# A change to a kernel

A Trainium2 kernel in raw Bass. Each change is traced through the code before it is run; then its result is given, and at the end why.

## The inputs

From the reference program:

~~~python
kernel_name = 'mk_gnn_ffn_d2_gnn_r32_20dd61'
~~~

The reference program's inputs, by name, type and shape:

~~~text
x: float32 [3125, 256]
src: int32 [53125]
dst: int32 [53125]
edge_attr_4: float32 [53125, 4]
edge_attr_8: float32 [53125, 8]
node_vec1: float32 [3125, 1]
L0_gnn_eps: float32 [1]
L0_gnn_W1: float32 [256, 512]
L0_gnn_b1: float32 [512]
L0_gnn_W2: float32 [512, 256]
L0_gnn_b2: float32 [256]
L0_gnn_gamma: float32 [256]
L0_gnn_beta: float32 [256]
L0_ffn_gate_w: float32 [256, 16]
L0_ffn_gate_b: float32 [16]
L0_ffn_w1: float32 [16, 256, 512]
L0_ffn_b1: float32 [16, 512]
L0_ffn_w2: float32 [16, 512, 256]
L0_ffn_b2: float32 [16, 256]
L0_ffn_gamma: float32 [256]
L0_ffn_beta: float32 [256]
L1_gnn_sc_w0: float32 [64, 64]
L1_gnn_sc_w1: float32 [64, 64]
L1_gnn_lin1_w0: float32 [64, 64]
L1_gnn_lin1_w1: float32 [64, 64]
L1_gnn_fc_w1: float32 [8, 64]
L1_gnn_fc_w2: float32 [64, 256]
L1_gnn_lin2_w00: float32 [64, 64]
L1_gnn_lin2_w01: float32 [64, 64]
L1_gnn_lin2_w10: float32 [64, 64]
L1_gnn_lin2_w11: float32 [64, 64]
L1_ffn_W1: float32 [256, 1024]
L1_ffn_b1: float32 [1024]
L1_ffn_Wg: float32 [1024, 8]
L1_ffn_bg: float32 [8]
L1_ffn_Wd: float32 [8, 1024, 256]
L1_ffn_bd: float32 [8, 256]
~~~

## The kernel

This version passes the check below. Parts that the changes do not touch are left out, as marked.

~~~python
from contextlib import ExitStack
import math
import concourse.bass as bass
from concourse import mybir
N, D = 3125, 256
E = 53125
P = 125
T = N // P
G = 5
NG = T // G
W = G * P
CUTS = [(0, 313), (313, W)]
SPANS = [(0, 112), (112, P)]
EC = E // P
ER = 25
EG = EC // ER
REC = 16
TAIL = 256
KC = 2
SB = KC * 128
NB = -(-E // SB)
NPAIR = NB + T - 1
HALVES = [(0, 128), (128, NB - 128)]
LANES = 256
WREC = D + 4
TOK = 128
EPS = 1e-5
MAGIC = 12582912.0
VALS = 128 * 6 + 800
OFF = 128 * 6
MUL = 64
INV_MUL = 1.0 / math.sqrt(MUL)
SILU_NORM = 1.679
C_S, C_X = math.sin(math.pi / 8.0), math.cos(math.pi / 8.0)
F32, BF16, I32, U32 = mybir.dt.float32, mybir.dt.bfloat16, mybir.dt.int32, mybir.dt.uint32
ALU, ACT, AX = mybir.AluOpType, mybir.ActivationFunctionType, mybir.AxisListType
ds = bass.ds
GNN_B1, GNN_B2, GNN_GAMMA, GNN_BETA, FFN0_B1, FFN1_B1 = 0, 4, 6, 8, 10, 74
VEC_ROWS = 82
GIN_HID = 512
class Kept:
    pass
HR = 6
class Phase:
    spent = []
    def __init__(self, nc, name):
        self.nc, self.name, self.ctx, self.taken = nc, name, ExitStack(), []
    def __enter__(self):
        self.ctx.__enter__()
        return self
    def __exit__(self, *what):
        self.ctx.__exit__(*what)
        self.spent += self.taken
        if what[0] is None and len(self.spent) > 70:
            self.nc.clear_and_free_semaphores(list(self.spent))
            self.nc.all_engine_barrier()
            self.spent.clear()
    def sb(self, name, shape, dt=F32):
        return self.ctx.enter_context(self.nc.sbuf_tensor(f"{self.name}_{name}", shape, dt))
    def ps(self, name, shape, dt=F32):
        return self.ctx.enter_context(self.nc.psum_tensor(f"{self.name}_ps_{name}", shape, dt))
    def sem(self, name):
        self.taken.append(self.nc.alloc_semaphore(f"{self.name}_{name}"))
        return self.taken[-1]
    def sems(self, name, n):
        return [self.sem(f"{name}{j}") for j in range(n)]
def pass_on(eng, gate):
    eng.sem_inc(gate, 1)
class GroupNorm:
    def __init__(self, ph):
        self.stats, self.mv = ph.sb("ln_stats", [128, G, 6]), ph.sb("ln_mv", [128, G, 2])
        self.std, self.rstd = ph.sb("ln_std", [128, G]), ph.sb("ln_rstd", [128, G])
        self.stats_done, self.mv_done = ph.sem("ln_stats_done"), ph.sem("ln_mv_done")
        self.std_done, self.rstd_done = ph.sem("ln_std_done"), ph.sem("ln_rstd_done")
        self.out_done, self.gate = ph.sem("ln_out_done"), ph.sem("ln_gate")
def group_stats(dve, k, ln, i, first=False):
    for j in range(G):
        dve.bn_stats(ln.stats[0:P, j, :], row(k.x_sb, i * G + j)).then_inc(ln.stats_done, 1)
    dve.wait_ge(ln.stats_done, i * G + G)
    if not first:
        dve.wait_ge(ln.out_done, i * G)
    pass_on(dve, ln.gate)
    for j in range(G):
        dve.bn_aggr(ln.mv[0:P, j, :], ln.stats[0:P, j, :]).then_inc(ln.mv_done, 1)
def group_root(act, k, ln, i):
    act.wait_ge(ln.mv_done, i * G + G)
    act.activation(ln.std[0:P, :], ln.mv[0:P, :, 1], ACT.Sqrt, bias=k.eps5[0:P, 0:1]).then_inc(ln.std_done, 1)
def group_rstd(dve, ln, i):
    dve.wait_ge(ln.std_done, i + 1)
    dve.reciprocal(ln.rstd[0:P, :], ln.std[0:P, :]).then_inc(ln.rstd_done, 1)
    dve.wait_ge(ln.mv_done, i * G + G)
    dve.wait_ge(ln.rstd_done, i + 1)
def group_tile(dve, k, ln, i, j, target):
    dve.tensor_scalar(target, row(k.x_sb, i * G + j), ln.mv[0:P, j, 0:1], ln.rstd[0:P, j:j + 1],
                      ALU.subtract, ALU.mult).then_inc(ln.out_done, 1)
def row(buf, at, lo=0, hi=None, parts=P):
    return buf[0:parts, ds(at, 1), lo:hi].rearrange("p o d -> p (o d)")
def keep_busy(pe, k, to, n):
    for i in range(n):
        pe.matmul(to, k.ident[:, :], k.iota[:, 0:256], start=(i == 0), stop=(i == n - 1))
def prepare(nc, k):
    BG = T * EG
    CW = 17
    chunks = [(c, min(128, BG - c)) for c in range(0, BG, 128)]
    with Phase(nc, "prep") as ph:
        rows, iota_i = ph.sb("rows", [VEC_ROWS, 128]), ph.sb("iota_i", [128, LANES], I32)
        dst_i, src_i = ph.sb("dst_i", [128, EC], I32), ph.sb("src_i", [128, EC], I32)
        ends, ends_tail = ph.sb("ends", [128, EC, 2], I32), ph.sb("ends_tail", [128, 2, 2], I32)
        ea4, ea8, rec = ph.sb("ea4", [128, EC, 4]), ph.sb("ea8", [128, EC, 8]), ph.sb("rec", [128, EC, REC])
        tail = ph.sb("tail", [128, 2 * REC])
        dst_f, fall, falls = ph.sb("dst_f", [128, EC]), ph.sb("fall", [128, EC]), ph.sb("falls", [128, 1])
        unsorted_i = ph.sb("unsorted", [128, 1], I32)
        tile_f, tile_h = ph.sb("tile_f", [128, EC]), ph.sb("tile_h", [128, EC], BF16)
        marks = ph.sb("marks", [128, T * EC], BF16)
        less = marks[:, 0:(T - 1) * EC].rearrange("p (t c) -> p t c", c=EC)
        tile_start, lane = ph.sb("tile_start", [128, T + 1]), ph.sb("lane", [128, 2])
        onehot = marks[:, :].rearrange("p (r t g) -> p r t g", r=ER, t=T)
        cum = ph.sb("cum", [128, ER + 1, BG], BF16)
        base, sel = ph.sb("base", [128, BG]), ph.sb("sel", [128, 2, BG])
        totals, totals_b = ph.sb("totals", [128, len(chunks)]), ph.sb("totals_b", [128, len(chunks), 128])
        pos_f, pos_i = ph.sb("pos_f", [128, EG, ER]), ph.sb("pos_i", [128, EC], I32)
        row_st, idx_st = ph.sb("row_st", [128, G, REC]), ph.sb("idx_st", [128, G], I32)
        ends_st = ph.sb("ends_st", [128, G, 2], I32)
        ends_t = [ph.sb(f"ends_t{h}", [128, 128, KC, 2], I32) for h in range(2)]
        ends_f = [ph.sb(f"ends_f{h}", [128, 128, KC, 2]) for h in range(2)]
        at_b, before_b = ph.sb("at_b", [128, T + 1]), ph.sb("before_b", [128, T + 1])
        pairs_n, some = ph.sb("pairs_n", [128, T]), ph.sb("some", [128, T])
        pair_end, shift, dshift = ph.sb("pair_end", [128, 2, T]), ph.sb("shift", [128, T]), ph.sb("dshift", [128, T])
        cmp, col = ph.sb("cmp", [128, 2, T]), ph.sb("col", [128, 2, 2])
        wide = ph.sb("wide", [128, 2, 2, 128])
        tile_row, block_row = ph.sb("tile_row", [128, 256]), ph.sb("block_row", [128, 256])
        chosen = ph.sb("chosen", [128, 2, NPAIR])
        stats, mv = ph.sb("stats", [128, T, 6]), ph.sb("mv", [128, T, 2])
        std, rstd, x_shift = ph.sb("std", [128, T]), ph.sb("rstd", [128, T]), ph.sb("x_shift", [128, T])
        below = ph.sb("below", [128, VALS])
        ps_small = ph.ps("small", [128, 4])
        ps_count = ph.ps("count", [128, T - 1, CW])
        ps_tot = ph.ps("tot", [128, 128])
        ps_wide = ph.ps("wide", [128, 512])
        ps_block, blocks_ready = ph.ps("block", [128, KC, 256]), ph.sem("blocks_ready")
        ps_two = [ph.ps(f"two{f}", [128, KC, NPAIR]) for f in range(2)]
        dst_in, src_in, ea_in, x_in = ph.sem("dst_in"), ph.sem("src_in"), ph.sems("ea_in", 2), ph.sems("x_in", NG)
        loaded, ident_zero, ident_made, zeroed, consts, dst_made, next_found, tail_made, spare_zero = (
            ph.sem(x) for x in ("loaded", "ident_zero", "ident_made", "zeroed", "consts", "dst_made", "next_found", "tail_made", "spare_zero"))
        step, iota_made, eps_made, lane_sum, falls_made, falls_sum, flag_made, less_made, counted = (
            ph.sem(x) for x in ("step", "iota_made", "eps_made", "lane_sum", "falls_made", "falls_sum", "flag_made", "less_made", "counted"))
        ends_packed, fields, ends_stored, tail_stored = ph.sem("ends_packed"), ph.sem("fields"), ph.sem("ends_stored"), ph.sem("tail_stored")
        ends_in, ends_made = ph.sems("ends_in", 2), ph.sem("ends_made")
        wide_made, rows_ready, chosen_made, field_ready = (ph.sem(x) for x in ("wide_made", "rows_ready", "chosen_made", "field_ready"))
        stats_done, mv_done, std_done, rstd_done, shift_done, xn_made, stored = (
            ph.sem(x) for x in ("stats_done", "mv_done", "std_done", "rstd_done", "shift_done", "xn_made", "stored"))
        cols_ready, cols_made, below_made = ph.sem("cols_ready"), ph.sem("cols_made"), ph.sem("below_made")
        onehot_made, cum_step, cum_ready, tot_ready, totb_ready, base_ready, base_kept = (
            ph.sem(x) for x in ("onehot_made", "cum_step", "cum_ready", "tot_ready", "totb_ready", "base_ready", "base_kept"))
        rank_ready, rank_read, rank_step, staged, gate = (ph.sem(x) for x in ("rank_ready", "rank_read", "rank_step", "staged", "gate"))
        scattered = ph.sems("scattered", G)
        block = ph.ctx.enter_context(nc.Block())
        vec_loads = 6 + 5
        @block.sync
        def _(sp):
            for a, b in SPANS:
                sp.dma_start(dst_i[a:b, :], k.dst.rearrange("(p c) -> p c", p=P)[a:b, :]).then_inc(dst_in, 16)
            for i in range(NG):
                for a, b in SPANS:
                    sp.dma_start(k.x_sb[a:b, i * G:i * G + G, :], k.x.rearrange("(t p) d -> p t d", p=P)[a:b, i * G:i * G + G, :])\
                      .then_inc(x_in[i], 16)
            def vec(at, a):
                n = a.shape[-1] // 128 if len(a.shape) == 1 else a.shape[0] * a.shape[1] // 128
                src = a.rearrange("(r c) -> r c", c=128) if len(a.shape) == 1 else a.rearrange("e (r c) -> (e r) c", c=128)
                sp.dma_start(rows[at:at + n, :], src).then_inc(loaded, 16)
            for at, a in ((GNN_B1, k.L0_gnn_b1), (GNN_B2, k.L0_gnn_b2), (GNN_GAMMA, k.L0_gnn_gamma), (GNN_BETA, k.L0_gnn_beta),
                          (FFN0_B1, k.L0_ffn_b1), (FFN1_B1, k.L1_ffn_b1)):
                vec(at, a)
            for to, a in ((k.gate_b, k.L0_ffn_gate_b), (k.bg, k.L1_ffn_bg), (k.gamma, k.L0_ffn_gamma), (k.beta, k.L0_ffn_beta),
                          (k.eps, k.L0_gnn_eps)):
                sp.dma_start(to[:, :], a.partition_broadcast(128)).then_inc(loaded, 16)
            sp.wait_ge(flag_made, 1)
            unsorted = sp.value_load(unsorted_i[0:1, 0:1], min_val=0, max_val=E)
            with sp.If(unsorted == 0):
                sp.wait_ge(ends_packed, 2)
                for a, b in SPANS:
                    sp.dma_start(k.ends[0:E, :].rearrange("(p c) w -> p c w", p=P)[a:b, :, :], ends[a:b, :, :]).then_inc(ends_stored, 16)
                sp.wait_ge(fields, 2)
# ... lines 184 to 228 left out
        def _(pool):
            pool.memset(k.ident[:, :], 0.0).then_inc(ident_zero, 1)
            pool.iota(iota_i[:, :], pattern=[[1, LANES]], base=0, channel_multiplier=0).then_inc(consts, 1)
# ... lines 232 to 234 left out
            pool.affine_select(out=k.ident[:, :], in_=k.ident[:, :], compare_op=ALU.not_equal, fill=1.0, base=0,
# ... lines 236 to 272 left out
        def _(pe):
            pe.wait_ge(consts, 3)
            pe.wait_ge(iota_made, 1)
            for c in range(2):
                last = pe.matmul(ps_small[:, c:c + 1], k.iota[0:1, c * 128:(c + 1) * 128], k.onesf[0:1, 0:1], start=True, stop=True)
# ... lines 278 to 280 left out
            pe.matmul(ps_small[0:P - 1, 3:4], k.ident[0:P, 1:P], dst_f[0:P, 0:1], start=True, stop=True).then_inc(next_found, 1)
# ... lines 282 to 310 left out
            for q in range(2):
                for c in range(2):
                    at = q * 256 + c * 128
                    last = pe.matmul(ps_wide[:, at:at + 128], wide[:, q, c, :], k.ident[:, :], start=True, stop=True)
            last.then_inc(rows_ready, 1)
            pe.wait_ge(ends_made, 2)
            for h, (at, n) in enumerate(HALVES):
                for u in range(KC):
                    last = pe.matmul(ps_block[:, u, at:at + n], ends_f[h][0:n, :, u, 1], k.ident[0:n, 0:n], start=True, stop=True)
# ... lines 320 to 326 left out
            pe.transpose(ps_tot[:, 0:VEC_ROWS], rows[:, :], k.ident[0:VEC_ROWS, 0:VEC_ROWS]).then_inc(cols_ready, 1)
        @block.vector
        def _(dve):
# ... lines 330 to 336 left out
            dve.tensor_copy(k.iota[:, :], iota_i[:, :]).then_inc(iota_made, 1)
# ... lines 338 to 358 left out
            with dve.If(unsorted != 0):
# ... lines 360 to 367 left out
                for r in range(ER):
                    dve.tensor_tensor(onehot[0:P, r, :, :], view[:, r, :].unsqueeze(1).to_broadcast([P, T, EG]),
                                      k.iota[0:P, 0:T].unsqueeze(2).to_broadcast([P, T, EG]), ALU.is_equal).then_inc(onehot_made, 1)
# ... lines 371 to 450 left out
            for q in range(2):
                for c in range(2):
                    dve.tensor_copy(wide[:, q, c, :], col[:, q, c:c + 1].to_broadcast([128, 128])).then_inc(wide_made, 1)
# ... lines 454 to 482 left out
def sum_neighbours(nc, k, m):
    RING, OB, ZB, WB, RB = 32, 4, 3, 2, 6
# ... lines 485 to 487 left out
    QB = 4
    NW = NB // QB
    assert NW * QB == NB and NPAIR >= NB
    with Phase(nc, "sum") as ph:
# ... lines 492 to 497 left out
        wide = [ph.sb(f"wide{b}", [128, QB, KC, WREC]) for b in range(2)]
# ... lines 499 to 515 left out
        def _(sp):
# ... lines 517 to 530 left out
            for g in range(NW):
                sp.wait_ge(w_kept, QB * (g + 1))
                sp.dma_start(k.edge_w[g * QB * SB:(g + 1) * QB * SB, :].rearrange("(b p u) w -> p b (u w)", b=QB, u=KC),
                             wide[g % 2][:, :, :, :].rearrange("p b u w -> p b (u w)")).then_inc(stored[g % 2], 16)
# ... lines 535 to 565 left out
        def _(pe):
            def turn(g):
# ... lines 568 to 570 left out
                pe.transpose(ps_t[:, :], rec[g % RB][:, :, :, :].rearrange("p b u w -> p (b u w)"), k.ident[:, :])\
# ... lines 572 to 587 left out
            pe.matmul(ps_lanes[:, :], k.onesf[0:1, :], k.iota[0:1, 0:P], start=True, stop=True).then_inc(lanes_made, 1)
# ... lines 589 to 610 left out
        def _(act):
# ... lines 612 to 617 left out
            def keep_weights(g, b):
                q = g * QB + b
                to, r = wide[g % 2], rec[g % RB]
                if b == 0:
                    if g >= 2:
                        act.wait_ge(stored[g % 2], 16 * (g // 2))
                    act.activation(to[:, :, :, D:WREC], r[:, :, :, 9:13], ACT.Copy)
                act.wait_ge(w_sum, q + 1)
                for u in range(KC):
                    act.activation(to[:, b, u, 0:128], ps_w[q % WB][:, u, 0:128], ACT.Copy, scale=r[:, b, u, 8:9])
                act.activation(to[:, b, :, 128:D], ps_w[q % WB][:, :, 128:D], ACT.Copy).then_inc(w_kept, 1)
# ... lines 629 to 663 left out
def gin_and_route(nc, k, m):
    HC = GIN_HID // 128
    GROUPS = [range(i * G, i * G + G) for i in range(NG)]
    with Phase(nc, "gin") as ph:
# ... lines 668 to 684 left out
        ps_h = [ph.ps(f"h{s}", [128, 512]) for s in range(4)]
        ps_o = [ph.ps(f"o{s}", [128, 512]) for s in range(2)]
        back, ps_l = ps_h[0:3], ps_h[3]
        ps_x = ps_t + [ps[:, 0:256].rearrange("p (q w) -> p q w", q=2) for ps in ps_o]
# ... lines 689 to 790 left out
        def _(act):
# ... lines 792 to 795 left out
            def keep_hidden(i):
                for c, (a, b) in enumerate(CUTS):
                    for f in range(HC):
                        act.wait_ge(hid_sum, i * 2 * HC + c * HC + f + 1)
                        act.activation(hid[:, f, a:b], ps_h[f][:, 0:b - a], ACT.Relu,
                                       bias=k.cols[:, GNN_B1 + f:GNN_B1 + f + 1]).then_inc(hid_made, 1)
            def keep_out(i):
                for c, (a, b) in enumerate(CUTS):
                    for f in range(2):
                        act.wait_ge(out_sum, i * 4 + 2 * c + f + 1)
                        pass_on(act, gate)
                        act.activation(h2[:, f, ds(i, 1), a:b].rearrange("p o w -> p (o w)"), ps_o[f][:, 0:b - a],
                                       ACT.Identity, bias=k.cols[:, GNN_B2 + f:GNN_B2 + f + 1]).then_inc(out_made, 1)
            keep_turned(0)
            keep_hidden(0)
            with act.Fori(1, NG) as i:
                keep_turned(i)
                keep_out(i - 1)
                keep_hidden(i)
            keep_out(NG - 1)
            act.wait_ge(step, 4 * NG + 2)
            act.activation(std[:, :], mv[:, :, 1], ACT.Sqrt, bias=k.eps5[:, 0:1]).then_inc(bn_std, 1)
            act.wait_ge(bn_ready, 1)
            def normalise(i):
                for j, t in enumerate(GROUPS[i]):
                    if i >= 2:
                        act.wait_ge(bn_turned, t - 2 * G + 1)
                    for f in range(2):
                        last = act.activation(bn[:, t % (2 * G), f, :], h2[:, f, i, j * P:(j + 1) * P],
                                              ACT.Identity, bias=shift[:, f:f + 1], scale=scale[:, f:f + 1])
                    last.then_inc(bn_made, 1)
            def rows_out(i):
                act.wait_ge(x_mv_done, G * (i + 1))
                act.activation(x_std[0:P, i * G:i * G + G], x_mv[0:P, i * G:i * G + G, 1], ACT.Sqrt, bias=k.eps5[0:P, 0:1]).then_inc(x_std_done, 1)
                act.wait_ge(x_shift_done, i + 1)
                for t in GROUPS[i]:
                    act.activation(k.xn_sb[0:P, t, :], k.x_sb[0:P, t, :], ACT.Identity, bias=x_shift[0:P, t:t + 1],
                                   scale=x_rstd[0:P, t:t + 1]).then_inc(xn_made, 1)
            normalise(0)
            normalise(1)
            for i in range(NG):
                rows_out(i)
                if i + 2 < NG:
                    normalise(i + 2)
            act.wait_ge(diff_made, 1)
            act.activation(ratio[0:P, :], diff[0:P, :], ACT.Exp).then_inc(ratio_made, 1)
        @block.tensor
        def _(pe):
            pe.wait_ge(k.gin_w_in, 48)
            def transposes(i, first=False):
                for j in range(G):
                    pe.wait_ge(h_made, i * G + j + 1)
                    if not first or j >= 2:
                        pe.wait_ge(kept, i * G + (j - 1 if j >= 2 else 0))
                    for f in range(2):
                        last = pe.transpose(ps_t[j % 2][:, f, 0:P], h[0:P, j, f * 128:(f + 1) * 128], k.ident[0:P, 0:P])
                    last.then_inc(turned, 1)
            def hidden(i):
                pe.wait_ge(kept, i * G + G)
                for c, (a, b) in enumerate(CUTS):
                    for f in range(HC):
                        if c:
                            pe.wait_ge(hid_made, i * 2 * HC + f + 1)
                        for q in range(2):
                            last = pe.matmul(ps_h[f][:, 0:b - a], w1[:, q, f * 128:(f + 1) * 128], h_t[:, q, a:b],
                                             start=(q == 0), stop=(q == 1))
                        last.then_inc(hid_sum, 1)
            def outputs(i, first=False):
                pe.wait_ge(hid_made, i * 2 * HC + 2 * HC)
                for c, (a, b) in enumerate(CUTS):
                    for f in range(2):
                        if c or not first:
                            pe.wait_ge(out_made, i * 4 + 2 * c + f - 1)
                        for q in range(HC):
                            last = pe.matmul(ps_o[f][:, 0:b - a], w2[:, q, f * 128:(f + 1) * 128], hid[:, q, a:b],
                                             start=(q == 0), stop=(q == HC - 1))
                        last.then_inc(out_sum, 1)
            transposes(0, first=True)
            hidden(0)
            transposes(1)
            outputs(0, first=True)
            hidden(1)
            with pe.Fori(2, NG) as i:
                transposes(i)
                outputs(i - 1)
                hidden(i)
            outputs(NG - 1)
            keep_busy(pe, k, ps_h[3][:, 0:256], 20)
            def turn_back(i):
                for t in GROUPS[i]:
                    pe.wait_ge(bn_made, t + 1)
                    if t >= BB:
                        pe.wait_ge(x_made, t - BB + 1)
                    for f in range(2):
                        last = pe.transpose(back[t % BB][0:P, f * 128:(f + 1) * 128], bn[:, t % (2 * G), f, :], k.ident[:, :])
                    last.then_inc(bn_turned, 1)
            def turn_rows(i):
                for t in GROUPS[i]:
                    pe.wait_ge(xn_made, t + 1)
                    if t >= XB:
                        pe.wait_ge(x_kept, t - XB + 1)
# ... lines 897 to 908 stand in the diff
                turn_rows(i)
                if i + 2 < NG:
                    turn_back(i + 2)
                logits(i)
def expert_blocks(n, picks):
    blocks = (N * picks + n * (TOK - 1)) // TOK
    return blocks + -blocks % 4
class Experts:
    def __init__(self, nc, ctx, name, n, picks, hid, last=False):
        self.last = last
        self.name, self.n, self.picks, self.hid = name, n, picks, hid
        self.cols = T * picks
        self.blocks, self.run = expert_blocks(n, picks), TOK
        def sb(what, shape, dt=F32):
            return ctx.enter_context(nc.sbuf_tensor(f"{name}_{what}", shape, dt))
        self.onehot = sb("onehot", [128, n, self.cols], BF16)
        self.prob = sb("prob", [128, self.cols])
        self.token = sb("token", [128, self.blocks], I32)
        self.place = sb("place", [128, self.blocks], I32)
        self.block_expert = sb("block_expert", [128, self.blocks], I32)
        self.bias_in = nc.alloc_semaphore(f"{name}_bias_in")
        self.wide = hid + D + 1 if last else D + 2
        self.rows = nc.dram_tensor(f"{name}_rows", [N, self.wide], F32, kind="Internal").ap()
        if not last:
            self.pick1 = sb("pick1", [128, self.blocks])
            self.raw_in = nc.alloc_semaphore(f"{name}_raw_in")
            self.results = nc.dram_tensor(f"{name}_results", [picks * N + self.blocks * TOK, D], F32, kind="Internal").ap()
    def hold_weights(self, nc, ctx):
        self.bias = ctx.enter_context(nc.sbuf_tensor(f"{self.name}_bias", [128, self.n, D], F32))
    def hold_table(self, nc, ctx):
        self.table_raw = ctx.enter_context(nc.sbuf_tensor(f"{self.name}_table_raw", [128, 2, 2, 128], F32))
def pick_slots(nc, k, m, bias_dram):
    n, cols, run = m.n, m.cols, m.run
    width, runs, MID = n * cols, m.blocks * (TOK // m.run), (TOK - 1) / 2
    cuts = [(a, min(a + 8, n)) for a in range(0, n, 8)]
    chunks = [(c, min(128, width - c)) for c in range(0, width, 128)]
    full = width // 128
    half = [(0, (cols + 3) // 4 * 2), ((cols + 3) // 4 * 2, cols)]
    BY_ACT = 20 if m.picks == 2 else 12
    HEAD, STEP = 8, 5
    with Phase(nc, f"{m.name}_slots") as ph:
        totals_b = ph.sb("totals_b", [128, len(chunks), 128], BF16)
        rank = ph.sb("rank", [128, n, cols])
        start_e, count_e, blk_n = ph.sb("start_e", [128, n + 1]), ph.sb("count_e", [128, n]), ph.sb("blk_n", [128, HEAD + n])
        blk_end, pad = [ph.sb(f"blk_end{b}", [128, HEAD + n]) for b in range(2)], ph.sb("pad", [128, n])
        end_col, past = ph.sb("end_col", [128, 1]), ph.sb("past", [128, runs], BF16)
        slot_f, home, home_h, lane_h = ph.sb("slot_f", [128, cols]), ph.sb("home", [128, cols]), ph.sb("home_h", [128, cols], BF16), ph.sb("lane_h", [128, cols], BF16)
        lane_at = ph.sb("lane_at", [128, TOK], BF16)
        by_lane = ph.sb("by_lane", [128, cols, TOK], BF16)
        by_home = ph.sb("by_home", [128, cols, m.blocks], BF16)
        valued = ph.sb("valued", [128, cols, 2, m.blocks], BF16)
        tile_of = ph.sb("tile_of", [128, cols], BF16)
        node_f, slot_place, spare, spare_one = (ph.sb(x, [128, m.blocks]) for x in ("node_f", "slot_place", "spare", "spare_one"))
        lane_one = ph.sb("lane_one", [128, m.picks])
        ps_small, ps_tot = ph.ps("small", [128, 128]), ph.ps("tot", [128, len(chunks)])
        ps_start, ps_past = ph.ps("start", [128, n]), ph.ps("past", [128, runs])
        ps_rank = [ph.ps(f"rank{c}", [128, (b - a) * cols]) for c, (a, b) in enumerate(cuts)]
        ps_token, ps_idle = ph.ps("token", [128, 2, m.blocks]), ph.ps("idle", [128, 256])
        lane_made, tot_ready, totb_ready, start_ready, rank_ready = (
            ph.sem(x) for x in ("lane_made", "tot_ready", "totb_ready", "start_ready", "rank_ready"))
        end_made, end_turned, past_made, past_sum = (ph.sem(x) for x in ("end_made", "end_turned", "past_made", "past_sum"))
        lane_one_made, by_home_made, by_lane_made = (ph.sem(x) for x in ("lane_one_made", "by_home_made", "by_lane_made"))
        tiles_valued, rest_valued, lanes_valued, placed = (ph.sem(x) for x in ("tiles_valued", "rest_valued", "lanes_valued", "placed"))
        prob_stored, raw_zero, step = ph.sem("prob_stored"), ph.sem("raw_zero"), ph.sem("step")
        block = ph.ctx.enter_context(nc.Block())
        flat = m.onehot[:, :, :].rearrange("p e c -> p (e c)")
        end = blk_end[n.bit_length() % 2] if n == 16 else blk_end[0]
        @block.tensor
        def _(pe):
            pe.matmul(ps_small[:, 0:1], k.iota[0:1, 0:128], k.onesf[0:1, 0:1], start=True, stop=True).then_inc(lane_made, 1)
            for c, (at, w) in enumerate(chunks):
                last = pe.matmul(ps_tot[0:w, c:c + 1], flat[0:P, at:at + w], k.ones[0:P, 0:1], start=True, stop=True)
            last.then_inc(tot_ready, 1)
            for c, (a, b) in enumerate(cuts):
                pe.matmul(ps_rank[c][0:P, :], k.tri[0:P, 0:P], flat[0:P, a * cols:b * cols], start=True, stop=False)
            pe.wait_ge(totb_ready, len(chunks) - full + 1)
            for q, (at, w) in enumerate(chunks):
                last = pe.matmul(ps_start[:, :], totals_b[0:w, q, :],
                                 k.below_h[0:w, OFF - at:OFF - at + width].rearrange("p (e c) -> p e c", c=cols)[:, :, 0],
                                 start=(q == 0), stop=(q == len(chunks) - 1))
# ... lines 989 to 1010 left out
            keep_busy(pe, k, ps_idle[:, :], 5)
# ... lines 1012 to 1030 left out
        def _(sp):
            with nc.allow_non_contiguous_dma(reason="3125 words or pairs of words, once"):
                for a, b in SPANS:
                    if m.last:
                        to, what = m.rows[:, m.hid + D:m.hid + D + 1].rearrange("(t p) o -> p (t o)", p=P)[a:b, :], m.prob[a:b, :]
                    else:
                        to = m.rows[:, D:D + 2].rearrange("(t p) q -> p t q", p=P)[a:b, :, :]
                        what = m.prob[a:b, :].rearrange("p (t q) -> p t q", q=2)
                    sp.dma_start(to, what).then_inc(prob_stored, 16)
# ... lines 1040 to 1050 left out
        def _(dve):
# ... lines 1052 to 1070 left out
            chain(dve.tensor_scalar(spare[:, :], k.iota[:, 0:m.blocks], float(TOK), float(m.picks * N), ALU.mult, ALU.add))
# ... lines 1072 to 1093 left out
            for a, b in half:
                wide = [P, b - a, m.blocks]
                dve.tensor_tensor(by_home[0:P, a:b, :], k.iota_h[0:P, 0:m.blocks].unsqueeze(1).to_broadcast(wide),
                                  home_h[0:P, a:b].unsqueeze(2).to_broadcast(wide), ALU.is_equal).then_inc(by_home_made, 1)
# ... lines 1098 to 1100 left out
            dve.tensor_scalar(past[0:n, :], k.iota[0:n, 0:runs], end_col[0:n, :], None, ALU.is_ge).then_inc(past_made, 1)
# ... lines 1102 to 1123 left out
def run_experts(nc, k, m, w1_dram, bias_row, function, beta=None):
    HC = m.hid // 128
    S, R, LEAD = 4, 8, 6
    with Phase(nc, f"{m.name}_run") as ph:
        w1 = [ph.sb(f"w1_{s}", [128, 2, m.hid]) for s in range(S)]
        rows = [ph.sb(f"rows{s}", [128, m.wide]) for s in range(R)]
# ... lines 1130 to 1132 left out
        HB = HC // 4
        ps_t = [ph.ps(f"t{b}", [128, 2, TOK]) for b in range(2)]
        ps_h = [[ph.ps(f"h{b}{c}", [128, 4, TOK]) for c in range(HB)] for b in range(2)]
# ... lines 1136 to 1159 left out
        def _(pe):
            def hidden(n):
# ... lines 1162 to 1166 left out
                for c in range(HC):
                    for q in range(2):
                        last = pe.matmul(ps_h[b][c // 4][:, c % 4, :], w1[s][:, q, c * 128:(c + 1) * 128],
# ... lines 1170 to 1183 left out
            keep_busy(pe, k, ps_idle[:, :], 11)
            for n in range(m.blocks + 2):
                if 1 <= n <= m.blocks:
                    hidden(n - 1)
                if n < m.blocks:
# ... lines 1189 to 1191 left out
                    for q in range(2):
                        last = pe.transpose(ps_t[n % 2][:, q, :], rows[n % R][:, q * 128:(q + 1) * 128], k.ident[:, :])
# ... lines 1194 to 1197 left out
        def _(act):
            def turn(i, first=False):
                for s in range(S):
# ... lines 1201 to 1204 left out
                    for c in range(HC):
# ... lines 1206 to 1208 left out
                        last = act.activation(hid[b][:, c, :], ps_h[b][c // 4][:, c % 4, :], function,
# ... lines 1210 to 1276 left out
def best_of(dve, chain, logit, best, score, place, onehot, n, iota_down):
    wide = [P, T, n]
    chain(dve.tensor_reduce(best, logit, AX.X, ALU.max))
    chain(dve.tensor_tensor(score, logit, best.unsqueeze(2).to_broadcast(wide), ALU.is_equal))
    chain(dve.tensor_tensor(score, score, iota_down.unsqueeze(1).to_broadcast(wide), ALU.mult))
    chain(dve.tensor_reduce(place, score, AX.X, ALU.max))
    chain(dve.tensor_tensor(onehot, iota_down.unsqueeze(1).to_broadcast(wide), place.unsqueeze(2).to_broadcast(wide), ALU.is_equal))
def make_iota_down(dve, chain, k, down, n):
    chain(dve.tensor_scalar(down, k.iota[0:P, 0:n], -1.0, float(n), ALU.mult, ALU.add))
# ... lines 1286 to 1294 left out
def combine_table(nc, k, m):
    TB, XB, YB = 3, 4, 3
    with Phase(nc, "table") as ph:
# ... lines 1298 to 1408 left out
        def _(act):
# ... lines 1410 to 1419 left out
            def normalise(i):
# ... lines 1421 to 1423 left out
                for j in range(G):
                    x, to = k.x_sb[0:P, i * G + j, :], xs[i % 2][0:P, j, :]
                    shift, rstd = x_shift[0:P, i % 2, j:j + 1], x_rstd[0:P, i % 2, j:j + 1]
                    act.activation(to[:, 0:MUL], x[:, 0:MUL], ACT.Identity, bias=shift, scale=rstd).then_inc(xs_made, 1)
                    act.activation(to[:, MUL:D].rearrange("p (c u) -> p c u", c=3), vectors_apart(x), ACT.Identity, bias=shift, scale=rstd)\
# ... lines 1429 to 1456 left out
        def _(pe):
            def turn(t):
# ... lines 1459 to 1461 left out
                for q in range(2):
                    last = pe.transpose(ps_t[t % TB][:, q, 0:P], xs[t // G % 2][0:P, t % G, q * 128:(q + 1) * 128], k.ident[0:P, 0:P])
# ... lines 1464 to 1481 left out
def sum_messages(nc, k):
# ... lines 1483 to 1492 left out
    with Phase(nc, "msg") as ph:
# ... lines 1494 to 1559 left out
        def _(act):
            rest = k.agg[:, T // 2:T, :].rearrange("p t d -> p (t d)")
            act.activation(rest, k.ident[:, 0:1].to_broadcast([128, (T - T // 2) * 2 * D]), ACT.Copy, scale=0.0).then_inc(rest_zero, 1)
# ... lines 1563 to 1573 left out
        def _(pe):
            pe.matmul(ps_lanes[:, :], k.onesf[0:1, :], k.iota[0:1, 0:P], start=True, stop=True).then_inc(lanes_made, 1)
# ... lines 1576 to 1651 left out
def update_and_route(nc, k, m):
# ... lines 1653 to 1656 left out
    with Phase(nc, "route1") as ph:
# ... lines 1658 to 1670 left out
        ps_o = ps_t
        ps_h = [ph.ps(f"h{s}", [128, 512]) for s in range(HB)]
        ps_l = [ph.ps(f"l{c}", [128, 512]) for c in range(2)]
        ps_r = [ph.ps(f"r{b}", [128, 512]) for b in range(2)]
        ring = ps_r + ps_h
        def row_bank(t, h):
            return (ps_h if t % G % 2 else ps_r)[h]
# ... lines 1678 to 1704 left out
        def _(dve):
            def update(t):
# ... lines 1707 to 1709 left out
                x, a, o = k.x_sb[0:P, t, :], k.node_a[0:P, t:t + 1], ps_o[t % 2][0:P, :, :].rearrange("p h d -> p (h d)")
# ... lines 1711 to 1744 left out
            dve.tensor_copy(join[:, :], k.ident[:, 0:m.n]).then_inc(join_made, 1)
            for q in range(1, QS):
                dve.wait_ge(join_made, q)
                dve.tensor_tensor(join[:, :], join[:, :], k.ident[:, q * QW:q * QW + m.n], ALU.add).then_inc(join_made, 1)
# ... lines 1749 to 1838 left out
        def _(pe):
# ... lines 1840 to 1846 left out
            def agg_turn(t):
                claim(free_r[t % 2])
                for q in range(4):
                    last = pe.transpose(ps_r[t % 2][:, q * 128:q * 128 + P], k.agg[0:P, t, q * 128:(q + 1) * 128], k.ident[0:P, 0:P])
                last.then_inc(agg_turned, 1)
                free_r[t % 2].append((agg_kept, t + 1))
            def products(t):
                pe.wait_ge(agg_kept, t + 1)
                claim(free_t[t % 2])
                for h in range(2):
                    for q in (h, h + 2):
                        last = pe.matmul(ps_o[t % 2][0:P, h, :], tile_t[t % UB][:, q, :], k.up_w[:, q, :],
# ... lines 1859 to 1868 left out
            def turn(tiles):
                for t in tiles:
# ... lines 1871 to 1873 left out
                    for q in range(2):
                        last = pe.transpose(ps_t[t % 2][:, q, 0:P], xs[0:P, t % G, q * 128:(q + 1) * 128], k.ident[0:P, 0:P])
# ... lines 1876 to 1897 left out
            def rows(tiles):
                for t in tiles:
                    j = t % G
                    for h in range(2):
# ... lines 1902 to 1904 left out
                        for c in range(4):
                            last = pe.transpose(row_bank(t, h)[0:P, c * 128:(c + 1) * 128], hid[:, 4 * h + c, j * P:(j + 1) * P], k.ident[:, :])
# ... lines 1907 to 1931 left out
def run_second_experts(nc, k, m):
    HC = m.hid // 128
    S, R, LEAD = 4, 6, 4
    X, PROB = m.hid, m.hid + D
    with Phase(nc, "last") as ph:
        rows = [ph.sb(f"rows{s}", [128, m.wide]) for s in range(R)]
# ... lines 1938 to 1945 left out
        def _(pe):
            def turn(n):
                pe.wait_ge(rows_in[n % R], 16 * (n // R + 1))
                for h in range(2):
                    if n >= 2:
                        pe.wait_ge(kept, 2 * (n - 2) + h + 1)
                    for c in range(4):
                        at = (4 * h + c) * 128
                        last = pe.transpose(ps_t[n % 2][h][:, c, :], rows[n % R][:, at:at + 128], k.ident[:, :])
# ... lines 1955 to 1964 left out
            keep_busy(pe, k, ps_idle[:, :], 12)
# ... lines 1966 to 2021 left out
def build(nc, inputs, out, stop=99):
# ... lines 2023 to 2030 left out
    with ExitStack() as ctx:
# ... lines 2032 to 2034 left out
        k.ident = sb("ident", [128, 128])
# ... lines 2036 to 2040 left out
        k.iota = sb("iota", [128, LANES])
# ... lines 2042 to 2113 left out
~~~

## The check

Each version is built for the chip and then run in the instruction-level simulator with its race detector on. The run must end, and the outputs must be finite and agree with the reference within bounds. A version can fail by a data race, a semaphore race, a deadlock, NaN or inf, wrong values, a read of memory that it has not written, or a refusal by the build. The simulator fills memory that was never written with NaN and refuses most reads of bytes that still belong to an earlier tile. The race detector takes semaphore waits and drains, with what follows from them, as order. Queue order serves between TensorE's matmuls and transposes, except in the row-tile case below; on another engine it does not order a compute instruction's write after an earlier compute instruction's read, whatever the distance. It also counts as data races, when nothing orders them, two engines on one PSUM bank and 32-partition quadrant, reads included; two matmuls from different row tiles of one tiling mode into one bank and quadrant; and two Pool instructions in which different Q7 cores both read or both write the same 16 partitions, the cores being counted from each operand's start partition. A wait on an engine's compute instruction covers its earlier compute instructions. Most reads of SBUF or PSUM bytes last written under another tensor's name are refused, padding included.

## Change 1, to the kernel above

~~~diff
--- before.py
+++ after.py
@@ -897,12 +897,14 @@
                     for q in range(2):
                         last = pe.transpose(ps_x[t % XB][:, q, 0:P], k.xn_sb[0:P, t, q * 128:(q + 1) * 128], k.ident[0:P, 0:P])
                     last.then_inc(x_turned, 1)
+                    keep_busy(pe, k, ps_o[1][:, 256:512], 1)
             def logits(i):
                 for t in GROUPS[i]:
                     pe.wait_ge(x_kept, t + 1)
                     for q in range(2):
                         last = pe.matmul(ps_l[0:P, t * m.n:(t + 1) * m.n], x_t[:, t % G, q, :], gw[:, q, :], start=(q == 0), stop=(q == 1))
                     last.then_inc(logit_sum, 1)
+                    keep_busy(pe, k, ps_o[1][:, 256:512], 1)
             turn_back(0)
             turn_back(1)
             for i in range(NG):
~~~

### Trace

1. The diff, one hunk, two added lines in the `@block.tensor` body of `gin_and_route`.
- In `turn_rows`, after `last.then_inc(x_turned, 1)`: `keep_busy(pe, k, ps_o[1][:, 256:512], 1)`, once per tile t.
- In `logits`, after `last.then_inc(logit_sum, 1)`: the same call, once per tile t.
Each reads `k.ident` and `k.iota[:, 0:256]` in SBUF and writes PSUM tensor `ps_o[1]`, columns 256 to 511. No semaphore is added or removed.

2. Legality. With n = 1, `keep_busy` issues one `pe.matmul(to, k.ident[:, :], k.iota[:, 0:256], start=True, stop=True)`. lhsT is [128, 128] fp32, rhs is [128, 256] fp32, the output is [128, 256] fp32, 1024 bytes per partition. `ps_o = [ph.ps(f"o{s}", [128, 512]) ...]` gives 512 × 4 = 2048 bytes, one whole bank, so bytes 1024 to 2047 lie inside it. No tensor is allocated. `k.ident` and `k.iota` are written in `prepare` under those names. The operands are legal and written.

3. Footprint. M = 128, so the filler writes all four quadrants of the bank of `ps_o[1]`. Nothing printed reads columns 256:512 after `keep_out(NG - 1)`; `CUTS` reach column 312 only in the earlier `outputs` stage.

4. Does the filler overwrite `ps_o[1]` before `keep_out` has read it? The first filler follows `pe.wait_ge(xn_made, 1)`. `xn_made` is incremented by an ACT activation in `rows_out(0)`, which is issued after `keep_out(NG - 1)`. The check counts a wait on an engine's compute instruction as covering its earlier compute instructions, and that wait closes this question.

5. Who else uses that bank? `ps_x = ps_t + [ps[:, 0:256].rearrange(...) for ps in ps_o]`. `ps_t` is indexed `j % 2`, so the last two entries of `ps_x` are columns 0:256 of `ps_o[0]` and `ps_o[1]`; with two `ps_t` entries `ps_x[3]` shares the filler's bank. The definition of `XB` is left out; the list as built has four slots, and the trips below use XB = 4. `turn_rows` transposes tile t into `ps_x[t % XB][:, q, 0:P]`, so tiles 3, 7, 11, 15, 19, 23 land in the bank of `ps_o[1]`, on 128 partitions.

6. Can `start=True` spoil data? The Trainium skill, "PSUM — Partial Sum Buffer", states that such a matmul clears the written-bits of its whole bank but leaves the data. The transposes into columns 0:256 are single writes, and the `logits` groups accumulate in `ps_l = ps_h[3]`, another bank; each filler comes after its group's `stop`. Values stay intact.

7. The reader of `ps_x`. The lines that copy `ps_x` into `x_t` and increment `x_kept` are left out. The printed lines still fix their role: `logits` waits `pe.wait_ge(x_kept, t + 1)` before reading `x_t` from SBUF, and slot reuse waits `pe.wait_ge(x_kept, t - XB + 1)`. The same page states that TensorE cannot read PSUM and that GpSimd and DMA cannot reach it, so that copy runs on VectorE or ScalarE, after `x_turned` reaches t + 1.

8. First trips of `turn_rows(0)`.
- t = 0, 1, 2: transposes go to `ps_t[0]`, `ps_t[1]`, `ps_o[0]`; the filler's bank has no reader in flight.
- t = 3: transposes write `ps_o[1]` columns 0:125 and 128:253; `x_turned` becomes 4; the filler is issued next with no wait. The copy of tile 3 is released by that same increment. Is the filler ordered with it? The filler carries no increment, and it follows the instruction that does, so the reader's wait does not cover it. In the other direction TensorE has waited on no `x_kept` value yet, since `t >= XB` is false. The two accesses are unordered.
- t = 4: `x_kept >= 1` covers tile 0 only, so this filler is also unordered with the copy of tile 3 (`x_kept` = 4).

9. Do disjoint columns help? The check counts two engines on one PSUM bank and quadrant as a data race, and the skill page says a different address in the same bank and quadrant still collides. Write at columns 256:512 against read at columns 0:256, same four quadrants: a conflict.

10. Later trips. In `logits(3)` the fillers at t = 15 to 18 follow `x_kept >= 16` to `19`, still short of the 20 that the copy of tile 19 gives; t = 19 is covered. Middle: t = 11 in `turn_rows(2)` waits `x_kept >= 8`, and its copy gives 12. Last: t = 23 waits `x_kept >= 20`, t = 24 waits 21, against 24 needed. The pattern repeats each time.

11. Weighing. Semaphore counts are unchanged, so no deadlock or semaphore race arises; the build has nothing to refuse; values survive. The one fault is the unordered bank sharing, first met at t = 3 of `turn_rows(0)`, and it is a missing order on every schedule. It rests on `XB` spanning the four slots that `ps_x` is built with; a smaller `XB` would leave the bank free. The forecast is a data race by PSUM bank conflict.

Verdict before the run: it fails with a data race (chance of passing: 6 in 100).

### Result

The version failed with a data race.

~~~text
PsumBankConflict: PSUM bank conflict (core 0): DVE READ(gin_ps_o1) and the earlier PE WRITE(gin_ps_o1) both use PSUM bank 7, partitions 0-31, and nothing orders them: the earlier instruction is PE instruction #1240 and engine DVE is only synchronized with PE instructions through #1236.
Prior Instruction I-17561 :  PE Matmult out=[dt.float32@gin_ps_o1_set+256:[[512, 128], [1, 256]]] in=[dt.float32@iota_set:[[256, 128], [1, 256]], dt.float32@ident_set:[[128, 128], [1, 128]]] start_tensor_calc=True stop_tensor_calc=True tile_size=(128, 128) tile_position=(0, 0) 
Current Instruction I-16777 : DVE TensorCopy wait:S[gin_x_turned]>=4 out=[dt.float32@gin_h_t_set+750:[[1250, 128], [1, 250]]] in=[dt.float32@gin_ps_o1_set:[[512, 128], [128, 2], [1, 125]]]  update:S[gin_x_kept]++1
~~~

## Trying a fix

Steps 8 and 9 already found it: DVE's copy released by `gin_x_turned` at 4 reads `gin_ps_o1`, bank 7, while PE #1240, the filler from `turn_rows`, writes its columns from 256; DVE is ordered only through #1236. Step 10's early `logits(3)` fillers need the same mending. Every filler needs a bank with no reader in flight.

~~~diff
--- before.py
+++ after.py
@@ -896,14 +896,15 @@
                         pe.wait_ge(x_kept, t - XB + 1)
                     for q in range(2):
+                        pe.matmul(ps_x[t % XB][:, q, 0:P], k.ident[:, :], k.iota[:, 0:P], start=True, stop=True)
                         last = pe.transpose(ps_x[t % XB][:, q, 0:P], k.xn_sb[0:P, t, q * 128:(q + 1) * 128], k.ident[0:P, 0:P])
                     last.then_inc(x_turned, 1)
-                    keep_busy(pe, k, ps_o[1][:, 256:512], 1)
             def logits(i):
                 for t in GROUPS[i]:
                     pe.wait_ge(x_kept, t + 1)
+                    if t == GROUPS[i][-1]:
+                        keep_busy(pe, k, ps_o[1][:, 256:512], G)
                     for q in range(2):
                         last = pe.matmul(ps_l[0:P, t * m.n:(t + 1) * m.n], x_t[:, t % G, q, :], gw[:, q, :], start=(q == 0), stop=(q == 1))
                     last.then_inc(logit_sum, 1)
-                    keep_busy(pe, k, ps_o[1][:, 256:512], 1)
             turn_back(0)
             turn_back(1)
~~~

In `turn_rows` each filler writes the slot its transpose is about to overwrite, after the same waits and before `x_turned`. In `logits` the `G` fillers follow `x_kept` reaching the group's last tile, so every copy from `ps_x` is done, and the last `logit_sum` increment covers them. Counts and space stay unchanged. The remaining risk is a left-out reader of these banks, or a transpose that does not overwrite the filler's value; earlier reuse of the slots makes both unlikely. Chance of passing: 92 in 100.

The patched version passed the check.

The run reported no unordered access; the patched version was not run on a chip. The patch cures the fault without a new wait. It gives up the filler after each tile's logits: five now run together before each group's last logits. In `turn_rows` two 125-column matmuls per tile replace one 256-column matmul. No run tested either placement alone.

## Why change 1 failed

The deciding rule comes from the message and from the Trainium skill, "PSUM — Partial Sum Buffer": two engines on one bank and quadrant collide even at disjoint columns. That page reports a hardware error and mostly wrong data for a colliding reader, so a chip would be harmed whenever the two overlap (not run). The unchanged kernel wrote this bank again only after `pe.wait_ge(x_kept, t - XB + 1)`.

The trace in hindsight. The forecast was right. Steps 8 and 9 decided it, and they hold. Step 5 took XB = 4 with its definition left out; the message confirms that tile 3 lands in `gin_ps_o1`, which settles the doubt in step 11. Step 7 inferred the reader from left-out lines; the message names a DVE TensorCopy that increments `gin_x_kept`. Step 10's further conflicts, in `turn_rows` and `logits(3)`, are not in the message, which names one conflict only; the patched version moves the fillers at both places, so no run shows them separately.

To carry over. When a filler matmul is aimed at unused columns of a PSUM tensor, list every slice or alias in that bank that VectorE or ScalarE reads or writes in the quadrants that the filler writes, and check that the filler is ordered against each such access. A filler issued after the instruction carrying the increment is not covered by a wait for that increment.
